# A change to a kernel

A Trainium2 kernel in raw Bass. Each change is traced through the code before it is run; then its result is given, and at the end why.

## The inputs

The reference program's inputs, by name, type and shape:

~~~text
L0_attn_x: float32 [1, 2048, 128]
L0_attn_ln1_w: float32 [128]
L0_attn_mu_r: float32 [128]
L0_attn_mu_k: float32 [128]
L0_attn_mu_v: float32 [128]
L0_attn_mu_w: float32 [128]
L0_attn_mu_g: float32 [128]
L0_attn_Wr: float32 [128, 128]
L0_attn_Wk: float32 [128, 128]
L0_attn_Wv: float32 [128, 128]
L0_attn_Wg: float32 [128, 128]
L0_attn_Wo: float32 [128, 128]
L0_attn_w0: float32 [128]
L0_attn_wA: float32 [128, 64]
L0_attn_wB: float32 [64, 128]
L0_attn_u: float32 [16, 8]
L0_attn_gn_w: float32 [16, 8]
L0_attn_gn_b: float32 [16, 8]
L0_attn_ln2_w: float32 [128]
L0_attn_ffn_w1: float32 [128, 512]
L0_attn_ffn_w2: float32 [512, 128]
L0_ffn_w_switch: float32 [128, 8]
L0_ffn_b_switch: float32 [8]
L0_ffn_w1: float32 [8, 128, 512]
L0_ffn_b1: float32 [8, 512]
L0_ffn_w2: float32 [8, 512, 128]
L0_ffn_b2: float32 [8, 128]
L0_c: float32 [1, 128]
L0_wmod: float32 [128, 768]
L1_attn_in_proj_w: float32 [512, 128]
L1_attn_conv_w: float32 [256, 1, 4]
L1_attn_conv_b: float32 [256]
L1_attn_x_proj_w: float32 [296, 256]
L1_attn_dt_proj_w: float32 [256, 8]
L1_attn_dt_proj_b: float32 [256]
L1_attn_A_log: float32 [256, 16]
L1_attn_D_param: float32 [256]
L1_attn_out_proj_w: float32 [128, 256]
L1_ffn_gate_w: float32 [16, 128]
L1_ffn_expert_bias: float32 [16]
L1_ffn_w_gate: float32 [16, 128, 128]
L1_ffn_w_up: float32 [16, 128, 128]
L1_ffn_w_down: float32 [16, 128, 128]
L1_ffn_shared_gate_w: float32 [128, 128]
L1_ffn_shared_up_w: float32 [128, 128]
L1_ffn_shared_down_w: float32 [128, 128]
L1_c: float32 [1, 128]
L1_wmod: float32 [128, 768]
~~~

## The kernel

This version passes the check below. Parts that the changes do not touch are left out, as marked.

~~~python
import itertools
from contextlib import ExitStack
import concourse.bass as bass
from concourse import mybir
P = 128
T = 2048
N = 512
NCH = T // N
WD_AT = 38600
ARENA_W = WD_AT + 3 * 17 * P
NT = T // P
H, DK = 16, 8
# ... lines 13 to 19 left out
NS = 16
DI = 2
KC = 4
DTR = 8
E1, TOPK = 16, 8
NQ = NCH * NS
TURNS = NCH * (E1 + 1)
LAG = 4
LAST = NCH - 1
SIDE_STEPS = {"y_copy": ["y_copy_0", "y_copy_1"], "gated": ["gated_0", "gated_1"], "rsF": ["lnF", "rsF"], "turned": ["g_turned"]}
def chain(engine, names, first=NS):
    return [((i + 1) * first + at, name, i) for i in range(LAST) for at, name in names if (engine, name, i) not in (("pe", "g_router", 1), ("act", "g_act", 1))]
def by_turn(*parts):
    table = {}
    for q, name, i in sorted(itertools.chain(*parts), key=lambda item: item[0]):
        table.setdefault(q, []).append((name, i))
    return table
SIDE_AT = {
    "pe": by_turn(chain("pe", [(5, "m_half"), (6, "m_out"), (7, "centre_x"), (8, "centreF"), (9, "varF"), (13, "g_router")]),
                  [(18, "Du0", 1), (19, "Du1", 1), (34, "Du0", 2), (50, "Du0", LAST), (51, "Du1", LAST)],
                  [(62, "g_router", 1), (45, "g_turn", 0), (NQ + 9, "g_turn", 1), (NQ + 15, "g_turn", 2), (NQ + 28, "g_turn", LAST)],
                  [(NQ + 8, "m_half", LAST), (NQ + 8, "m_out", LAST), (NQ + 11, "centreF", LAST), (NQ + 13, "varF", LAST), (NQ + 17, "g_router", LAST)]),
    "act": by_turn(chain("act", [(2, "y_copy"), (6, "gam"), (7, "sqF"), (9, "rsF"), (11, "modF"), (12, "g_act"), (12, "x_hi")]),
                   [(63, "g_act", 1), (46, "turned", 0), (NQ + 10, "turned", 1), (NQ + 16, "turned", 2), (NQ + 29, "turned", LAST)],
                   [(NQ + 11, "sqF", LAST), (NQ + 14, "rsF", LAST), (NQ + 16, "modF", LAST), (NQ + 18, "g_act", LAST), (NQ + 19, "x_hi", LAST)]),
    "dve": by_turn(chain("dve", [(10, "normF")]), [(NQ + 5, "gated", LAST), (NQ + 9, "x_mamba", LAST), (NQ + 15, "normF", LAST)],
                   [(start + k // pace, f"gating{k}", i) for i, (start, pace) in enumerate(((28, 1), (NQ + 1, 4), (NQ + 6, 1), (NQ + 20, 1))) for k in range(4)]),
    "pool": by_turn(chain("pool", [(1, "gated"), (7, "x_mamba"), (12, "x_lo")]), [(NQ + 20, "x_lo", LAST)]),
}
def side_names(name, i):
    if name.startswith("gating"):
        return G_LAST if name[-1] == "0" and i == LAST else G_STEPS[int(name[-1])]
    if name == "g_act" and i < LAST:
        return ["g_act", "g_one"]
    return SIDE_STEPS.get(name, [name])
TURN_BANK = (2, 3, 1, 1)
GATE_BANK = (1, 0, 1, 3)
TAKEN = -2.7182817e38
LAG_E = 4
H_PARTS = LAG_E + 1
W_SLOTS = 7
H_RING = 3
WD_PARTS, WD_STEP = 9, 6
WD_FIRST = 2
SPLIT_AT = {18 + 4 * k: k for k in range(WD_FIRST, WD_PARTS)}
RAW_AT = {24 + 4 * k: k + 2 for k in range(WD_FIRST, WD_PARTS - 2)}
CARRY_TURNS = 2
GATE_PE = {1: [("gate0", 1)], 2: [("gate1", 1)], 3: [("gate0", 2)], 4: [("gate1a", 2)], 5: [("gate1", 2)],
           6: [("gate0a", 3)], 7: [("gate0", 3)], 8: [("gate1a", 3)], 9: [("gate1", 3)],
           10: [("z0", 2)], 11: [("z1", 2)], 12: [("z0", 3)], 13: [("z1", 3)], 14: [("z0", 1)], 15: [("z1", 1)]}
GATE_ACT = {1: ("gate", 0, 1), 2: ("gate", 1, 1), 3: ("gate", 0, 2), 5: ("gate", 1, 2), 7: ("gate", 0, 3), 9: ("gate", 1, 3),
            10: ("z", 0, 2), 11: ("z", 1, 2), 12: ("z", 0, 3), 13: ("z", 1, 3), 14: ("z", 0, 1), 15: ("z", 1, 1)}
STEP_POOL = {4: ("dtg_0", 1), 6: ("dtg_1", 1), 8: ("du_0", 1), 10: ("du_1", 1), 12: ("z0_full", 2), 14: ("z1_full", 2), 15: ("z0_full", 3), 16: ("z1_full", 3),
             17: ("dtg_0", 2), 20: ("dtg_1", 2), 21: ("du_0", 2), 24: ("du_1", 2), 25: ("z0_full", 1), 28: ("z1_full", 1),
# ... lines 74 to 90 stand in the diff
    return next((p for p in range(q - 1, -1, -1) if b_bank(p) == b_bank(q) and p not in POOL_DBU), None)
ROUTE_SCALE = 2.826
VEC = ["ln1_w", "mu_r", "mu_k", "mu_v", "mu_w", "mu_g", "w0", "u", "gn_w", "gn_b", "ln2_w",
       "c0", "c1", "b_rows", "eps5", "eps6", "two", "one", "x_low", "x_sign", "w_low", "w_sign",
       "dt_b0", "dt_b1", "D0", "D1", "cb0", "cb1"] + [f"cw{c}_{j}" for c in range(DI) for j in range(KC)] + \
    [f"A{c}_{n}" for c in range(DI) for n in range(NS)]
CORE = {"centre": P, "mean": P, "eye": P}
CST = {"head_sum": P, "gn_mean": P, "gn_centre": P, "reduce": 2 * 32, "spread": DK * P}
CSTB = {"iota": E0 * CAP, "tri": P, "ones": P, "rank": NT * E0, "seg": NT * E0, "iota_p": E0, "b_switch": NT * E0,
        "w_switch": E0, "b1": E0 * NF, "b2": E0 * P}
WC = {"diag": DI * P, "in": 2 * DI * P, "xp": DI * (DI * P + 3 * 2 * NS + 3 * DTR), "dtp": DI * P, "out": DI * P, "gate": E1, "g_bias": NT // NCH * E1}
BC3 = 3 * 2 * NS
XPW = DI * P + 3 * 2 * NS + 3 * DTR
DT3 = slice(BC3, BC3 + 3 * DTR)
WA = {"Wr": P, "Wk": P, "Wv": P, "Wg": P, "Wo": P, "wA": LORA, "wB": P, "w1": F, "w2": F}
def columns(widths):
    at, out = 0, {}
    for name, w in widths.items():
        out[name] = (at, w)
        at += w
    return out, at
def each_chunk(*steps):
    return [(s, i) for i in range(NCH) for s in steps]
def layernorm(k):
    return ([(f"centre{k}", i) for i in range(NCH)] + [(f"var{k}", i) for i in range(NCH)],
            [(f"sq{k}", i) for i in range(NCH)] + each_chunk(f"ln{k}", f"rs{k}"),
            each_chunk(f"norm{k}", f"mod{k}"))
def rmsnorm(k):
    return (each_chunk(f"ms{k}"), [(f"sq{k}", i) for i in range(NCH)] + each_chunk(f"ln{k}", f"rs{k}"),
            each_chunk(f"norm{k}"))
ORDER = [0, 2, 4, 6, 1, 3, 5, 7]
NR = NCH * DK
LAG_R = 9
KV_AHEAD = 4
CENTRE_BANK, VAR_BANK, SUM_BANK = (1, 2, 6, 0), (4, 5, 7, 3), (0, 1, 0, 3)
SILU_FROM = 24
FIRST_MIX = {"v": 0, "lora_a": 1, "k": 2}
MIXED = {"v": ("Wv", "mu_v"), "lora_a": ("wA", "mu_w"), "k": ("Wk", "mu_k"), "r": ("Wr", "mu_r"), "g": ("Wg", "mu_g")}
PROJECT_AT = {24: [("g", 0)], 25: [("g", 1)], 26: [("head_ruk", 3)], 28: [("g", 2)], 30: [("g", 3)]}
COPY_AT = {25: [("g_silu", 0)], 26: [("g_silu", 1), ("gn_gates", 0)], 28: [("gn_gates", 1)], 29: [("g_silu", 2)], 30: [("gn_gates", 2)], 31: [("g_silu", 3)]}
RUK_AT, BONUS_AT, V_LO_AT, SUM_AT = {22: 3}, {27: 3}, {}, {2 * DK - 1: 0, 3 * DK - 1: 1, NR - 2: 2}
for _j in range(LAST):
    _q, _late = _j * DK, int(_j == 0)
    PROJECT_AT.update({_q + _late: [("v", _j + 1)], _q + 2 + _late: [("lora_a", _j + 1)], _q + 3 + _late: [("k", _j + 1)], _q + 4 + _late: [("lora_b", _j + 1)],
                       _q + 6: [("r", _j + 1)], _q + 7: [("head_ruk", _j)]})
    COPY_AT.update({_q + 1 + _late: [("v_copy", _j + 1), ("v_hi", _j + 1)], _q + 3 + _late: [("lora_tanh", _j + 1)], _q + 4 + _late: [("k_copy", _j + 1)],
                    _q + 5 + _late: [("w_exp", _j + 1), ("decay", _j + 1)], _q + 7: [("r_copy", _j + 1)]})
    RUK_AT[_q + 2 + 2 * _late], BONUS_AT[_q + 7], V_LO_AT[_q + 1 + _late] = _j, _j, _j + 1
PROJECT_AT[2], COPY_AT[3] = [("r", 0)], [("r_copy", 0)]
PROJECT_BANK = {("v", 0): (6, ("lnA", 2)), ("lora_a", 0): (7, ("lnA", 3)), ("k", 0): (4, ("mod_copy", 0)), ("lora_b", 0): (5, ("mod_copy1", 0)), ("r", 0): (1, ("lnB", 1)),
                ("v", 1): (3, ("lnB", 3)), ("v", 2): (3, ("r_copy", 1)), ("v", 3): (3, ("r_copy", 2)),
# ... lines 142 to 151 left out
def sequences():
# ... lines 153 to 232 left out
        [("h_turned", 2), ("h_turned", 3)], one("slot_row", "scale_row", "buf0"), [("e_relu", 1)])
    add(dve, ln_dve, one(*R_STEPS[:8]), [("h_turned_lo", 0)], one(*R_STEPS[8:]))
    for t in range(NT):
        if t % 4 == 2 and t < NT - 4:
            dve.append(("h_turned_lo", t // 4 + 1))
        dve.append(("onehot", t))
        if t in SCALE_STEPS:
            dve.append((SCALE_STEPS[t], 0))
    add(dve, one("buf1"), [("e_relu", 0)])
    for e in range(E0):
        pe += [("e_down", e)] + ([("e_up", e + 2)] if e + 2 < E0 else []) + [(f"combine{j}", 0) for j in COMBINE_AFTER.get(e, ())]
        act += [("y_hi", e)] + ([("e_relu", e + 2)] if e + 2 < E0 and e + 2 not in RELU_DVE else [])
        dve += [(f"place{(3 * e + j) % E0}", (3 * e + j) // E0) for j in range(2)] + [("y_sum", e), (f"place{(3 * e + 2) % E0}", (3 * e + 2) // E0)] + \
            ([("e_relu", e + 2)] if e + 2 in RELU_DVE else []) + [("y_lo", e)]
    combine = lambda i: [(f"combine{e}", i) for e in range(E0)]
    places = lambda i: [(f"place{e}", i) for e in range(E0)]
    xb, z = (lambda i: [("xb0", i), ("xb1", i)]), (lambda i: [("z0", i), ("z1", i)])
    sums = lambda i: [("moe_sum", i), ("moe_scaled", i)]
    conv = lambda c, i: [(f"conv{c}_{j}", i) for j in range(KC - 1)]
    ln_rs, xb_copy = (lambda i: [("lnE", i), ("rsE", i)]), (lambda i: [("xb0_copy", i), ("xb0_scaled", i), ("xb1_copy", i), ("xb1_scaled", i)])
    u, z_silu, dt = (lambda i: [("u0", i), ("u1", i)]), (lambda i: [("z0_silu", i), ("z1_silu", i)]), (lambda i: [("dt0", i), ("dt1", i)])
    raw, sp = (lambda i: [("bc_hi", i), ("dt_hi", i)]), (lambda i: [("sp_0", i), ("sp_1", i)])
    add(pe, [(f"combine{j}", 0) for j in range(E0 - 2, E0)], combine(1), [("centreE", 0)], combine(2), [("varE", 0), ("centreE", 1)], combine(3), [("varE", 1)], xb(0),
        [("centreE", 2), ("varE", 2)], xb(1), [("centreE", 3), ("varE", 3)], xb(2), xb(3),
        [("bc", 0), ("gate0", 0), ("bc", 1), ("gate1", 0), ("z0", 0), ("bc", 2), ("z1", 0)], dt(0), [("bc", 3)], dt(1), dt(2), dt(3))
    add(act, one("a_exp"), [("sqE", 0)], ln_rs(0), [("sqE", 1), ("modE", 0)], ln_rs(1), xb_copy(0), [("sqE", 2), ("modE", 1)], ln_rs(2), xb_copy(1), [("sqE", 3), ("modE", 2)], ln_rs(3),
        [("modE", 3)], u(0), one("dt_w_hi"), xb_copy(2), raw(0), u(1), xb_copy(3), [("gate0_tanh", 0)], raw(1), u(2), [("gate1_tanh", 0), ("z0_silu", 0)], raw(2),
        [("z1_silu", 0)], u(3), one("bc_mid"), sp(0), sp(1), sp(2), sp(3))
    norm_e = lambda i: [("normE", i)]
    rest = lambda i: [("bc_r1", i), ("dt_parts", i)]
    add(dve, [("kept_x", 0), ("kept_x", 1)], sums(0), places(3), one("xb_zero"), [("kept_x", 2)], sums(1), norm_e(0), [("kept_x", 3)], sums(2), norm_e(1), sums(3), conv(0, 0), norm_e(2), conv(1, 0), norm_e(3),
        conv(0, 1), conv(1, 1), one("dt_w"), conv(0, 2), rest(0), conv(1, 2), conv(0, 3), rest(1), conv(1, 3), one("a_neg", "st_zero"), rest(2), [("dt_hi", LAST), ("dt_parts", LAST)],
        [("dtg_0", 0), ("dtg_1", 0), ("bc_hi", LAST), ("bc_r1", LAST), ("dbu0", 0)])
    for k in range(WD_FIRST):
        add(pool, [("w_hi", k), ("w_lo", k)])
    add(pool, each_chunk("x_moe"), [("bc_lo", 0), ("du_0", 0), ("du_1", 0)])
    def side_add(engine, q):
        for name, j in SIDE_AT[engine].get(q, ()):
            engines[engine].extend((step, j) for step in side_names(name, j))
    def y_names(q):
        j, y = divmod(q - LAG, NS)
        return ([("Du1", 2)] if (j, y) == (2, 0) else []) + [(f"y{y}_{c}", j) for c in range(DI)]
    for q in range(NQ + TURNS + LAG_E):
        i, n = divmod(q, NS)
        m = q - NQ
        mi, e = divmod(m, E1 + 1)
        if q < NQ:
            decs = [(f"dec{n}_0", i), (f"dec{n}_1", i)]
            act += decs
            if q in MID_AT:
                act.append(("bc_mid", MID_AT[q]))
            if n == 1 and 1 < q and i <= LAST:
# ... lines 285 to 291 stand in the diff
                pe += [("Du0", 0), ("Du1", 0)]
        else:
            side_add("pe", q)
            if 0 < m < TURNS:
                pe += ([(f"hg{e}", mi)] if m in LATE[2:] else []) + [(f"hu{e}", mi)]
        if m == 0:
            pe += [("hg0", 0)] + y_names(q) + [("hg2", 0)] + y_names(q + 1) + [("hu0", 0)]
        elif LAG <= q < NQ + LAG - 1:
            pe += y_names(q + (m > 0))
        if m >= LAG_E:
            pe.append((f"hd{(m - LAG_E) % (E1 + 1)}", (m - LAG_E) // (E1 + 1)))
        if LAG <= q and q in GATE_PE:
            pe += GATE_PE[q]
        if q < NQ:
            side_add("pe", q)
        if q in GATE_ACT:
            kind, c, j = GATE_ACT[q]
            act += [(f"gate{c}_tanh", j), (f"gate{c}_two", j)] if kind == "gate" else [(f"z{c}_tanh", j), (f"z{c}_half", j), (f"z{c}_one", j)]
        side_add("act", q)
        if q in SPLIT_AT:
            act.append(("w_hi", SPLIT_AT[q]))
            pool.append(("w_lo", SPLIT_AT[q]))
        if q in EARLY_AT:
            j, early = divmod(EARLY_AT[q], E1 + 1)
            pe.append((f"hg{early}", j))
            act.append((f"hg_copy{early}", j))
        if 0 <= m < TURNS:
            act.append((f"silu{e}", mi))
        if 1 <= m <= TURNS:
            act.append((f"h_hi{(m - 1) % (E1 + 1)}", (m - 1) // (E1 + 1)))
        if q + 1 < NQ and q + 1 not in POOL_DBU:
            dve.append((f"dbu{(q + 1) % NS}", (q + 1) // NS))
        if q < NQ:
            dve += [(f"st{n}_0", i), (f"st{n}_1", i)]
            if q in BY_POOL:
                pool.append((f"dbu{BY_POOL[q] % NS}", BY_POOL[q] // NS))
            pool.append((f"sc{n}", i))
            if q in STEP_POOL:
                pool.append(STEP_POOL[q])
            if q in LO_AT:
                pool.append(("bc_lo", LO_AT[q]))
        side_add("dve", q)
        side_add("pool", q)
        if 0 <= m < TURNS:
            dve += [(f"hh{e}", mi)] + ([(f"hw{e}", mi)] if e < E1 else [])
            pool.append((f"h_lo{e}", mi))
            if mi and e == LAG_E + 1:
                dve.append(("x_out", mi - 1))
    dve.append(("x_out", NCH - 1))
    return {"pe": pe, "act": act, "dve": dve, "pool": pool}
SCALE_AT = NT - 5
# ... lines 343 to 349 left out
def build(nc, X_in, vec_in, core_in, cst_in, wA_in, wmod_in, cstB_in, wB1_in, wB2_in, wC_in, sel_in, wD_in, out):
# ... lines 351 to 363 left out
    wc_at, wc_n = columns(WC)
    ctx = ExitStack()
    with ctx:
# ... lines 367 to 380 left out
        c_rows_kept, b_rows_kept, b_loaded = map(sem, ["c_rows_kept", "b_rows_kept", "b_loaded"])
# ... lines 382 to 386 left out
        def upto(step, i=0):
            engine, n = count[step, i]
            return finished[engine], n
# ... lines 390 to 406 left out
        wC = sb("wC", [P, wc_n])
# ... lines 408 to 411 left out
        ASIDE = sb("aside", [P, 2 * N])
# ... lines 413 to 418 left out
        with nc.sbuf_tensor("arena", [P, WD_AT], f32) as ARENA:
# ... lines 420 to 430 left out
        def area(at, n):
            if at >= WD_AT:
                return over_arena(f"area{at}", at, n, f32)
            return ARENA[:, at:at + n]
# ... lines 435 to 446 left out
        def WC_(name):
            a, w = wc_at[name]
            return wC[:, a:a + w]
        wd_flat = over_arena("wD", WD_AT, 3 * (E1 + 1) * P, f32r)
        SV = T + 1
        S = area(0, DK * SV).rearrange("p (v t) -> p v t", v=DK)
        H1 = wC[:, 0:T + 1]
        M0 = area(2 * 2052, T)
        at = DK * SV
        HLN, M2, K, R, DEC, V, G = (area(at + j * T, T) for j in range(7))
        at += 7 * T
        PR = area(at, 8 * N).rearrange("p (s t) -> p s t", s=8)
        v_parts = over_arena("v_parts", WD_AT, 2 * T, f32r).rearrange("p (s t) -> p s t", s=2)
        KVX = over_arena("kv_aside", WD_AT + 2 * T, 2 * N, f32).rearrange("p (s t) -> p s t", s=2)
        WP = over_arena("folded", WD_AT + 2 * T + 2 * N, 4 * P + LORA, f32)
        wp_at = {name: (k * P, wa_at[w][1]) for k, (name, w) in enumerate((n, MIXED[n][0]) for n in ("v", "k", "r", "g", "lora_a"))}
        TA = over_arena("lora_tanh", WD_AT + 2 * T + 2 * N + 4 * P + LORA, N, f32)
# ... lines 464 to 466 left out
        f_x_parts = over_arena("f_x_parts", WD_AT + 4 * F, 2 * T, f32r).rearrange("p (s t) -> p s t", s=2)
# ... lines 468 to 470 left out
        wA = area(at, wa_n)
        cst = area(at + wa_n, cst_n)
        f_w_parts = [F_W_HI[:], over_arena("f_w_lo", at + wa_at["w1"][0], 2 * F, f32r)]
        spread_r = over_arena("spread_r", at + wa_n + cst_at["spread"][0], DK * P, f32r)
        assert at + wa_n + cst_n <= WD_AT, at + wa_n + cst_n
        wmod = area(4 * 2052, 2 * 6 * P).rearrange("p (l k) -> p l k", l=2)
        cstB = area(0, cb_n)
        assert cb_n <= 2780
        place_at = (4100, WD_AT - E0 * N - 104, DK * SV + 3 * T)
        PTS = [over_arena(f"place{k}", at_k, E0 * N, f32r).rearrange("p (e t) -> p e t", e=E0) for k, at_k in enumerate(place_at)]
        WB = area(8200, 8192)
# ... lines 482 to 485 left out
        HT = over_arena("h_turned", WD_AT, 2 * T, f32r).rearrange("p (s t) -> p s t", s=2)
        OH1 = over_arena("onehot", WD_AT + 2 * T, T, f32r).rearrange("p (s c) -> p s c", s=2)
        YB = over_arena("y", WD_AT, 2 * E0 * P, f32r).rearrange("p (s e m) -> p s e m", s=2, e=E0)
        Y32 = area(33000, 2 * P).rearrange("p (s m) -> p s m", s=2)
        at = DK * SV + 7 * T
        BUF = area(at, E0 * CAP)
        HS = area(at + 1024, 2 * N).rearrange("p (s f t) -> p s f t", s=2, f=NF)
        small = lambda k: area(2780 + k * P, P)
        TOKEN_ROW = [small(k)[0:NT] for k in (7, 8)]
        small3 = lambda k: small(k).rearrange("p (t e) -> p t e", e=E0)
        tiny = lambda k: area(at + 3072 + k * NT, NT)
        ST = area(0, ST_RING * N).rearrange("p (k t) -> p k t", k=ST_RING)
        te_at, xbp_at, wide_at = 8200, 12296, 16400
        assert te_at + 2 * T <= xbp_at and xbp_at + DI * (T + 3) <= wide_at
        TE = area(te_at, T)
        HC = over_arena("layer_in", WD_AT + 2 * T, T, f32)
        tanh_at = [te_at + (2 + c) * N for c in range(DI)] + [WD_AT + E0 * 2 * P + k * N for k in range(4)]
        assert tanh_at[-1] + N <= WD_AT + 2 * T
        ZT = {(c, i): over_arena(f"z_tanh{c}_{i}", tanh_at[2 * (i - 1) + c], N, f32) for i in range(1, NCH) for c in range(DI)}
        XBP = area(xbp_at, DI * (T + 3)).rearrange("p (c t) -> p c t", c=DI)
        at = wide_at
        U, Z, DTG, DU = (area(at + j * DI * T, DI * T).rearrange("p (c t) -> p c t", c=DI) for j in range(4))
        at += 4 * DI * T
        ring = lambda buf, s: buf.rearrange("p (s t) -> p s t", s=s)
        CBR = ring(area(at, C_RING * N), C_RING)
        DBU = ring(area(at + C_RING * N, DBU_RING * N), DBU_RING)
        assert at + (C_RING + DBU_RING) * N <= WD_AT
        WM = 3 * (E1 + 1)
        whi_at = ST_RING * N
        prc_at = whi_at + WM * P
        raw_at = prc_at + PR_RING * N
        assert raw_at + 2 * WD_STEP * P <= wide_at
        PRC = ring(area(prc_at, PR_RING * N), PR_RING)
        WRAW = ring(area(raw_at, 2 * WD_STEP * P), 2)
        R1 = area(place_at[0], T)
        DT_HI, DT_X, DT_WHI, DT_W = (over_arena(name, at_k, n, f32r)[DT3] for name, at_k, n in
                                     (("dt_hi", place_at[0], T), ("dt_x", wide_at + 4 * DI * T + C_RING * N, T), ("dt_w_hi", 2780, DI * P), ("dt_w", WD_AT + 3 * T, DI * P)))
        SPR0 = area(te_at, DI * N).rearrange("p (c t) -> p c t", c=DI)
        def step_size(c, i):
            return SPR0[:, c, :] if i == 0 else ch(DU[:, c, :], i)
        def dt_bank(c, i):
            return bank(0) if (c, i) == (1, LAST) else half(c, i)
        HD, TF = Z[:, 0, :], Z[:, 1, :]
        x_parts = over_arena("x_parts", wide_at, 2 * T, f32r).rearrange("p (s t) -> p s t", s=2)
        w_parts = [w.rearrange("p (k m) -> p k m", k=WM) for w in (over_arena("w_hi", whi_at, WM * P, f32r), wd_flat)]
        first_parts = W_FIRST[:].rearrange("p (s k m) -> p s k m", s=2, m=P)
        first_raw = W_FIRST_RAW[:].rearrange("p (s k m) -> p s k m", s=2, m=P)[:, 1]
        DBU_POOL = area(WD_AT, DI * N).rearrange("p (c t) -> p c t", c=DI)
        def weights(part, k):
            return first_parts[:, part, k, :] if k < WD_FIRST * WD_STEP else w_parts[part][:, k, :]
        def dbu_at(q):
            return DBU_POOL if q in POOL_DBU else DBU[:, dbu_slot(q):dbu_slot(q) + DI, :]
        at = 16400 + 3 * DI * T
        rings_at = wide_at + 4 * DI * T
        tail_at = rings_at + (C_RING + DBU_RING) * N
        assert tail_at + N <= WD_AT
        chunk_of = lambda buf, c, i: buf[:, c, i * N:(i + 1) * N]
        slot_at = lambda buf, c, i: wide_at + (2 if buf is DTG else 3) * DI * T + c * T + i * N
        H_HI = [over_arena(f"h_hi{r}", a, N, f32r) for r, a in enumerate([0, N, 2 * N, 3 * N, slot_at(DU, 1, LAST)])]
        H_LO = [over_arena(f"h_lo{r}", a, N, f32r) for r, a in enumerate([4 * N, 5 * N, 6 * N, 7 * N, slot_at(DTG, 1, LAST)])]
# ... lines 546 to 553 stand in the diff
        raw_part = lambda k: WRAW[:, k % 2, 0:(wd_part(k).stop - wd_part(k).start) * P].rearrange("p (k m) -> p k m", m=P)
        DIAG = lambda c: WC_("diag")[:, c * P:(c + 1) * P]
        GAM = lambda i: ch(DTG[:, 0, :], i)
        WEIGHT = lambda i: TF[:, i * N + 128:i * N + 192]
        LEFT = lambda i: TF[:, i * N + 192:i * N + 256]
        INVERSE = lambda i: TF[:, i * N + 256:i * N + 260]
        SELECT = lambda i: TF[:, i * N + 320:i * N + 384]
        row_at = [raw_at + k * N for k in range(3)] + [rings_at + k * N for k in range(W_SLOTS - 3)]
        ROW = [area(a, N) for a in row_at]
        WT = [area(a, N)[0:E1] for a in (tail_at, prc_at, prc_at + N, prc_at + 2 * N)]
        hd_bank = lambda i: 2 * (i % 2)
        def gate_bank(i, lo, hi):
            return bank(GATE_BANK[i])[:, lo:hi]
        def scores(i, k):
            return gate_bank(i, 64 * k, 64 * (k + 1))
        def ch(buf, i, off=0):
            return buf[:, i * N + off:(i + 1) * N + off]
        def half(h, i, rows=P):
            return ps[0:rows, (4 * h + i) * N:(4 * h + i + 1) * N]
        def bank(b, lo=0, hi=P):
            return ps[lo:hi, b * N:(b + 1) * N]
        modcol = lambda layer, k: mod[:, 6 * layer + k:6 * layer + k + 1]
        SA, CA, GA, SB_, CB, GB = range(6)
        block = ctx.enter_context(nc.Block())
        def bcast(col2, e):
            return col2.unsqueeze(2).to_broadcast([P, col2.shape[1], e])
        def expert_b1(e, f):
            a = cb_at["b1"][0] + e * NF + f
            return cstB[:, a:a + 1]
        @block.sync
        def _(sp):
            sp.dma_start(core[:], core_in).then_inc(core_loaded, 16)
            for i in range(NCH):
                sp.dma_start(ch(X, i), ch(X_in, i)).then_inc(x_loaded[i], 16)
                if i == 0:
                    sp.dma_start(vec[:], vec_in).then_inc(vec_loaded, 16)
            sp.dma_start(wmod, wmod_in).then_inc(wmod_loaded, 16)
            sp.dma_start(cst, cst_in).then_inc(cst_loaded, 16)
            sp.dma_start(wA, wA_in).then_inc(wa_loaded, 16)
            sp.dma_start(sel[:], sel_in).then_inc(wc_loaded, 16)
            sp.wait_ge(*upto("prod7", NCH - 1))
            sp.wait_ge(*upto("o", NCH - 1))
            sp.dma_start(cstB, cstB_in).then_inc(cstb_loaded, 16)
            sp.dma_start(w1B, wB1_in).then_inc(wb_loaded, 16)
            sp.dma_start(w2B, wB2_in).then_inc(wb_loaded, 16)
            for k in range(WD_FIRST):
                sp.dma_start(first_raw[:, wd_part(k), :], wD_in[:, wd_part(k), :]).then_inc(wd_loaded[k], 16)
            sp.wait_ge(*upto("g", LAST))
            sp.dma_start(wC[:], wC_in).then_inc(wc_loaded, 16)
            for k, (row, dst, landed) in enumerate((("slot_row", SLB, slots_loaded), ("scale_row", SCB, scales_loaded))):
                sp.wait_ge(*upto(row))
                sp.dma_start(token_rows[k].rearrange("c (t p) -> (c t) p", p=P), TOKEN_ROW[k]).then_inc(token_kept, 16)
                sp.wait_ge(token_kept, 16 * (k + 1))
                for i in range(NCH):
                    sp.dma_start(ch(dst, i), token_rows[k][i:i + 1, :].partition_broadcast(P)).then_inc(landed[i], 16)
            def keep_c_rows(i):
                sp.wait_ge(*upto("bc_r1", i))
                sp.dma_start(c_rows[i * NS:(i + 1) * NS, :], ch(R1, i)[NS:2 * NS]).then_inc(c_rows_kept, 16)
# ... lines 612 to 618 stand in the diff
            def c_row(q):
                i = q // NS
                if q % NS == 0:
                    sp.wait_ge(c_rows_kept, 16 * (i + 1))
                if q >= C_RING:
                    sp.wait_ge(*turn("sc{}", q - C_RING))
                sp.dma_start(CBR[:, q % C_RING, :], c_rows[q:q + 1, :].partition_broadcast(P)).then_inc(c_loaded[q % C_RING], 16)
            def raw_weights(k):
                if k >= WD_FIRST + 2:
                    sp.wait_ge(*upto("w_lo", k - 2))
                sp.dma_start(raw_part(k), wD_in[:, wd_part(k), :]).then_inc(wd_loaded[k], 16)
            keep_c_rows(0)
            for q in range(C_RING):
                c_row(q)
            b_row(next(iter(POOL_DBU)))
            for i in range(1, NCH):
                keep_c_rows(i)
            sp.wait_ge(*upto(f"conv1_{KC - 2}", NCH - 1))
            for k in range(WD_FIRST, WD_FIRST + 2):
                raw_weights(k)
            for q in range(C_RING, NQ):
                c_row(q)
                if q - C_RING in B_ROW_AT:
                    b_row(B_ROW_AT[q - C_RING])
                if q in RAW_AT:
                    raw_weights(RAW_AT[q])
            def store(i):
                sp.wait_ge(*upto("x_out", i))
                sp.dma_start(out[:, i * N:(i + 1) * N], X[:, i * N:(i + 1) * N]).then_inc(out_stored, 16)
            def weight_row(i, e):
                r = i * E1 + e
                if e == 0:
                    sp.wait_ge(*upto("g_turned", i))
                    sp.dma_start(rows[i * E1:(i + 1) * E1, :], WT[i]).then_inc(rows_kept, 16)
                    sp.wait_ge(rows_kept, 16 * (i + 1))
                if r == 0:
                    sp.wait_ge(*upto("w_lo", WD_PARTS - 1))
                elif r == 3:
                    sp.wait_ge(*upto(f"sc{NS - 1}", NCH - 1))
                if r >= W_SLOTS:
                    sp.wait_ge(*upto(f"hw{(r - W_SLOTS) % E1}", (r - W_SLOTS) // E1))
                sp.dma_start(ROW[r % W_SLOTS], rows[i * E1 + e:i * E1 + e + 1, :].partition_broadcast(P)).then_inc(row_loaded[r % W_SLOTS], 16)
            for i in range(NCH):
                for e in range(E1):
                    if i and e == E1 - 4:
                        store(i - 1)
                    weight_row(i, e)
            store(NCH - 1)
            sp.wait_ge(out_stored, 16 * NCH)
        @block.tensor
        def _(pe):
# ... lines 670 to 878 left out
            def in_proj(step, col0, i, bank_read):
                a = wc_at["in"][0] + col0
                for c in range(DI):
                    pe.wait_ge(*upto(bank_read[c], i))
                    mm(half(1 - c, i), wC[:, a + c * P:a + (c + 1) * P], ch(HC, i), start=True, stop=True).then_inc(*done(f"{step}{c}", i))
# ... lines 884 to 911 left out
            def z(c):
                a = wc_at["in"][0] + (DI + c) * P
                pe.wait_ge(*upto(f"gate{c}_tanh", 0))
                mm(half(c, 0), wC[:, a:a + P], ch(HC, 0), start=True, stop=True).then_inc(*done(f"z{c}", 0))
# ... lines 916 to 937 left out
            def gates(q):
                for step, i in GATE_PE.get(q, ()):
                    if step[0] == "z":
# ... lines 941 to 944 left out
                        a = wc_at["in"][0] + DI * P
                        mm(bank(2 + c), wC[:, a + c * P:a + (c + 1) * P], ch(HC, i), start=True, stop=True).then_inc(*done(step, i))
# ... lines 947 to 974 left out
            def out_product(c, i, step):
                a = wc_at["out"][0] + c * P
                pe.wait_ge(*upto(f"gated_{c}", i))
                mm(bank(2 * (i % 2)), wC[:, a:a + P], ch(U[:, c, :], i), start=(c == 0), stop=(c == DI - 1)).then_inc(*done(step, i))
# ... lines 979 to 990 left out
            def var_f(i):
                pe.wait_ge(*upto("sqF", i))
                mm(bank(2 * (i % 2)), CORE_("mean"), ch(TF, i), start=True, stop=True).then_inc(*done("varF", i))
            def g_router(i):
# ... lines 995 to 997 left out
                for t in range(NT // NCH):
                    last = mm(scores(i, 1)[:, t * E1:(t + 1) * E1], HD[:, (4 * i + t) * P:(4 * i + t + 1) * P], WC_("gate"), start=True, stop=True)
# ... lines 1000 to 1004 left out
                elif i == 1:
                    pe.wait_ge(*upto("gated_1", LAST))
                elif i == 2:
                    pe.wait_ge(*upto("g_w", 1))
                else:
                    pe.wait_ge(*upto("g_turned", i - 1))
                for t in range(NT // NCH):
                    last = nc.tensor.transpose(bank(TURN_BANK[i], 0, E1)[:, t * P:(t + 1) * P], WEIGHT(i)[:, t * E1:(t + 1) * E1], CORE_("eye"))
                last.then_inc(*done("g_turn", i))
            side = {"Du0": lambda i: d_u(0, i), "Du1": lambda i: d_u(1, i), "m_half": m_half, "m_out": m_out, "centre_x": centre_x, "centreF": centre_f, "varF": var_f, "g_router": g_router, "g_turn": g_turn}
            def side_work(q):
                for name, j in SIDE_AT["pe"].get(q, ()):
                    side[name](j)
            def product(out, k, x, wait_lo, start=True, stop=True):
                for wp, xp, last in ((0, 0, False), (1, 0, False), (0, 1, True)):
                    if last and wait_lo:
                        pe.wait_ge(*upto(*wait_lo))
                    r = mm(out, weights(wp, k), x[xp], start=start and (wp, xp) == (0, 0), stop=stop and last)
                return r
            def down(m):
                i, e = divmod(m, E1 + 1)
                if e == 0:
                    pe.wait_ge(*(upto("x_out", i - 2) if i >= 2 else upto("lnF", LAST) if i else upto("g_w", 1)))
                pe.wait_ge(*upto(f"h_hi{e}", i))
                product(bank(hd_bank(i)), 3 * e + 2, [H_HI[m % H_PARTS], H_LO[m % H_PARTS]], (f"h_lo{e}", i),
                        start=(e == 0), stop=(e == E1)).then_inc(*done(f"hd{e}", i))
            def gate_product(m):
                i, e = divmod(m, E1 + 1)
                pe.wait_ge(*upto("x_lo", i))
                if m in EARLY:
                    k, b = EARLY.index(m), 5
                    pe.wait_ge(*upto("w_lo", part_of(3 * e)))
                    pe.wait_ge(*(expert("hg_copy{}", EARLY[k - 1]) if k else turn("dbu{}", ONE_BANK - 1)))
                else:
                    k = LATE.index(m)
                    b = 5 - k % 2
                    if k == 0:
                        pe.wait_ge(*upto("w_lo", WD_PARTS - 1))
                        pe.wait_ge(*expert("hg_copy{}", EARLY[-1]))
                    elif k == 1:
                        pe.wait_ge(*turn("dbu{}", NQ - 1))
                    else:
                        pe.wait_ge(*expert("silu{}", LATE[k - 2]))
                product(bank(b), 3 * e, [ch(x_parts[:, p, :], i) for p in range(2)], None).then_inc(*done(f"hg{e}", i))
            def up_product(m):
                i, e = divmod(m, E1 + 1)
                pe.wait_ge(*(weighted(m - 2) if m >= 2 else upto(f"st{NS - 1}_{m}", NCH - 1)))
                product(bank(6 + m % 2), 3 * e + 1, [ch(x_parts[:, p, :], i) for p in range(2)], None).then_inc(*done(f"hu{e}", i))
            def spread_b(q):
                i, n = divmod(q, NS)
                if q >= 2:
# ... lines 1056 to 1069 stand in the diff
                if q == 0:
                    d_u(0, 0)
                    d_u(1, 0)
                side_work(q)
                if q in EARLY_AT:
                    gate_product(EARLY_AT[q])
            side_work(NQ)
            gate_product(0)
            y_sum(NQ - LAG)
            gate_product(2)
            y_sum(NQ - LAG + 1)
            up_product(0)
            for m in range(1, TURNS + LAG_E):
                side_work(NQ + m)
                if m in LATE[2:]:
                    gate_product(m)
                if m < TURNS:
                    up_product(m)
                if m < LAG - 1:
                    y_sum(NQ + m + 1 - LAG)
                if m >= LAG_E:
                    down(m - LAG_E)
        @block.scalar
        def _(act):
            A = nc.scalar.activation
            def square_of(step, src, dst, waits, i):
                for w in waits:
                    act.wait_ge(*upto(w, i))
                A(ch(dst, i), src, ACT.Square).then_inc(*done(step, i))
            def square(step, src, dst, waits):
                for i in range(NCH):
                    square_of(step, src(i), dst, waits, i)
            def rsqrt_of(k, h, buf, eps, waits, i):
                for w in waits:
                    act.wait_ge(*upto(w, i))
                A(ch(buf, i), half(h, i), ACT.Ln, bias=eps).then_inc(*done(f"ln{k}", i))
                act.wait_ge(*upto(f"ln{k}", i))
                A(ch(buf, i), ch(buf, i), ACT.Exp, scale=-0.5).then_inc(*done(f"rs{k}", i))
            def rsqrt(k, h, buf, eps, waits):
                for i in range(NCH):
                    rsqrt_of(k, h, buf, eps, waits, i)
            def evict(step, h, dst, func, waits, rows=P, scale=1.0):
                for i in range(NCH):
                    for w in waits:
                        act.wait_ge(*upto(w, i))
                    A(ch(dst, i)[0:rows], half(h, i, rows), func, scale=scale).then_inc(*done(step, i))
            nc.scalar.preload_act_table_set("natural_log_exp_and_others")
            act.wait_ge(vec_loaded, 16)
            A(mtmp[:, 0:2], vec[:, VEC.index("c0"):VEC.index("c1") + 1], ACT.Exp, scale=-1.0).then_inc(*done("c_exp"))
            square("sqA", lambda i: half(0, i), T1, ["centreA"])
            rsqrt("A", 1, T1, col("eps5"), ["varA"])
# ... lines 1121 to 1312 left out
            def gate_tanh(c, i):
                act.wait_ge(*upto(f"gate{c}", i))
                A(ch(DTG[:, c, :], i), half(c, 0) if i == 0 else bank(2 + c), ACT.Tanh, scale=0.5).then_inc(*done(f"gate{c}_tanh", i))
                if i:
                    act.wait_ge(*upto(f"gate{c}_tanh", i))
                    A(ch(DTG[:, c, :], i), ch(DTG[:, c, :], i), ACT.Identity, bias=col("two")).then_inc(*done(f"gate{c}_two", i))
# ... lines 1319 to 1348 left out
            def sq_f(i):
                act.wait_ge(*upto("centreF", i))
                A(ch(TF, i), bank(2 * (i % 2) + 1), ACT.Square).then_inc(*done("sqF", i))
            def rs_f(i):
# ... lines 1353 to 1355 left out
                A(ch(TF, i), bank(2 * (i % 2)), ACT.Ln, bias=col("eps5")).then_inc(*done("lnF", i))
                act.wait_ge(*upto("lnF", i))
                A(ch(TF, i), ch(TF, i), ACT.Exp, scale=-0.5).then_inc(*done("rsF", i))
# ... lines 1359 to 1367 left out
            def mod_f(i):
                act.wait_ge(*upto("normF", i))
                A(ch(HD, i), ch(HD, i), ACT.Identity, scale=modcol(1, CB), bias=modcol(1, SB_)).then_inc(*done("modF", i))
# ... lines 1371 to 1378 left out
            def x_hi(i):
                act.wait_ge(*upto("modF", i))
                A(ch(x_parts[:, 0, :], i), ch(HD, i), ACT.Copy).then_inc(*done("x_hi", i))
            act.wait_ge(*upto("a_neg"))
            def decays(q):
# ... lines 1384 to 1387 left out
                for c in range(DI):
# ... lines 1389 to 1392 left out
                    A(bank(6 + c), ch(DTG[:, c, :], i), ACT.Exp,
# ... lines 1394 to 1403 left out
            def split(k):
                act.wait_ge(wd_loaded[k], 16)
                if k == WD_FIRST:
                    act.wait_ge(*upto("bc_lo", LAST))
# ... lines 1408 to 1422 left out
            def gate_copy(m):
# ... lines 1424 to 1426 left out
                if k in GAM_SLOT:
                    act.wait_ge(*upto("x_mamba", GAM_SLOT[k]))
                A(GATED[k], bank(5), ACT.Copy).then_inc(*done(f"hg_copy{e}", i))
            for q in range(NQ):
                decays(q)
                side_work(q)
                if q in EARLY_AT:
                    gate_copy(EARLY_AT[q])
# ... lines 1435 to 1443 left out
            for q in range(TURNS):
                i, e = divmod(q, E1 + 1)
                side_work(NQ + q)
                if q in EARLY:
                    gate = GATED[EARLY.index(q)]
# ... lines 1449 to 1460 left out
        def _(dve):
# ... lines 1462 to 1760 left out
            for c in range(DI):
                dve.wait_ge(*upto(f"sp_{c}", 0))
                stt(ch(DTG[:, c, :], 0), ch(DTG[:, c, :], 0), 2.0, step_size(c, 0), ALU.add, ALU.mult).then_inc(*done(f"dtg_{c}", 0))
            ts(ch(BC, LAST), half(1, LAST, BC3), col("b_rows")[0:BC3], None, ALU.mult).then_inc(*done("bc_hi", LAST))
            bc_r1(LAST)
            def dbu(q):
# ... lines 1767 to 1770 left out
                r = DVE_TURNS.index(q)
                if r >= DBU_RING // DI:
                    dve.wait_ge(*turn("st{}_1", DVE_TURNS[r - DBU_RING // DI]))
                tt(dbu_at(q), bank(b_bank(q)).unsqueeze(1).to_broadcast([P, DI, N]), DU[:, :, i * N:(i + 1) * N],
# ... lines 1775 to 1778 left out
            def norm_f(i):
                dve.wait_ge(*upto("rsF", i))
                tt(ch(HD, i), bank(2 * (i % 2) + 1), ch(TF, i), ALU.mult).then_inc(*done("normF", i))
# ... lines 1782 to 1802 left out
            best8 = lambda i: TF[:, i * N + 264:i * N + 296].rearrange("p (t k) -> p t k", k=8)
# ... lines 1804 to 1835 left out
            for q in range(NQ):
                if q + 1 in DVE_TURNS:
# ... lines 1838 to 1844 left out
            for q in range(TURNS):
# ... lines 1846 to 1852 left out
                gate = GATED[EARLY.index(q)] if q in EARLY else SG[LATE.index(q) % 2]
# ... lines 1854 to 1863 left out
        def _(pool):
# ... lines 1865 to 1935 left out
            def bc_lo(i):
                pool.wait_ge(*upto("bc_mid", i))
                nc.gpsimd.tensor_tensor(ch(BC, i)[0:32], ch(R1, i)[0:32], ch(BC, i)[0:32], ALU.subtract).then_inc(*done("bc_lo", i))
            def dtg(c, i):
                pool.wait_ge(*upto(f"gate{c}_two", i))
                mul(ch(DTG[:, c, :], i), ch(DTG[:, c, :], i), step_size(c, i)).then_inc(*done(f"dtg_{c}", i))
            def du(c, i):
# ... lines 1943 to 1945 left out
                mul(ch(DU[:, c, :], i), ch(U[:, c, :], i), step_size(c, i)).then_inc(*done(f"du_{c}", i))
# ... lines 1947 to 1949 left out
            bc_lo(0)
# ... lines 1951 to 1967 left out
            def dbu(q):
                i, n = divmod(q, NS)
                j = list(POOL_DBU).index(q)
                pool.wait_ge(b_loaded, 16 * (j + 1))
                pool.wait_ge(*upto("du_1", i))
                if j:
                    pool.wait_ge(*turn("st{}_1", list(POOL_DBU)[j - 1]))
                mul(DBU_POOL, B_ROW[:].unsqueeze(1).to_broadcast([P, DI, N]), DU[:, :, i * N:(i + 1) * N]).then_inc(*done(f"dbu{n}", i))
            def x_lo(i):
                pool.wait_ge(*upto("x_hi", i))
                nc.gpsimd.tensor_tensor(ch(x_parts[:, 1, :], i), ch(HD, i), ch(x_parts[:, 0, :], i).bitcast(f32), ALU.subtract).then_inc(*done("x_lo", i))
# ... lines 1979 to 1986 left out
            for q in range(NQ):
# ... lines 1988 to 1998 left out
                if q in LO_AT:
                    bc_lo(LO_AT[q])
# ... lines 2001 to 2012 left out
def kernel(**inputs):
# ... lines 2014 to 2043 left out
    wC = np.concatenate([wc[n] for n in WC], 1)
# ... lines 2045 to 2075 left out
    c = {"iota": row(1 + np.arange(E0 * CAP)), "tri": np.triu(np.ones((P, P))) - 1, "ones": np.ones((P, P)),
         "rank": row(np.tile(E0 - experts, NT)), "seg": row(np.tile(np.arange(NT) > 0, E0)),
         "iota_p": slots, "b_switch": row(np.tile(F0["b_switch"], NT)), "w_switch": F0["w_switch"],
         "b1": F0["b1"].reshape(E0, NF, P).transpose(2, 0, 1).reshape(P, -1), "b2": row(F0["b2"].reshape(-1))}
# ... lines 2080 to 2085 left out
    arrays = {"x": x, "vec": vec, "core": core, "cst": cst, "wA": wA, "wmod": wmod, "cstB": cstB, "wB1": w1B, "wB2": w2B, "wC": wC,
# ... lines 2087 to 2095 left out
~~~

## The check

Each version is built for the chip and then run in the instruction-level simulator with its race detector on. The run must end, and the outputs must be finite and agree with the reference within bounds. A version can fail by a data race, a semaphore race, a deadlock, NaN or inf, wrong values, a read of memory that it has not written, or a refusal by the build. The simulator fills memory that was never written with NaN and refuses most reads of bytes that still belong to an earlier tile.

## Change 1, to the kernel above

~~~diff
--- before.py
+++ after.py
@@ -74,17 +74,19 @@
              29: ("dtg_0", 3), 32: ("dtg_1", 3), 36: ("du_0", 3), 40: ("du_1", 3)}
 MID_AT, LO_AT = {0: 1, 1: 2, 2: 3}, {3: 1, 5: 2, 7: 3}
 C_RING, DBU_RING, PR_RING, ST_RING = 4, 6, 2 * LAG, 8
-EARLY_AT = {32: 1, 33: 3, 35: 5, 36: 7, 42: 9, 43: 11, 47: 13, 48: 18, 49: 20, 51: 15, 52: 22, 58: 24, 59: 26, 60: 28, 62: 30, 63: 32}
+EARLY_AT = {32: 1, 33: 3, 35: 5, 36: 7, 42: 9, 43: 11, 44: 6, 46: 8, 47: 13, 48: 18, 49: 20, 50: 10, 51: 15, 52: 22, 53: 12, 54: 24, 55: 26, 56: 28, 57: 14, 58: 30, 59: 32, 60: 19, 61: 23}
 EARLY = list(EARLY_AT.values())
 LATE = [m for m in range(TURNS) if m not in EARLY]
-GAM_SLOT = {3: 0, 10: 1, 15: 2}
+GAM_SLOT = {3: 0, 11: 1, 22: 2}
 ONE_BANK = 30
-POOL_DBU = {7: 4, 13: 10, 19: 14, 27: 23, 37: 33, 52: 48, 57: 54, 61: 58}
+POOL_DBU = {5: 2, 47: 43, 52: 48, 56: 53, 59: 56, 62: 59}
 BY_POOL = {ahead: q for q, ahead in POOL_DBU.items()}
-B_ROW_AT = {4: 13, 10: 19, 14: 27, 23: 37, 33: 52, 48: 57, 54: 61}
+B_ROW_AT = {2: 47, 43: 52, 48: 56, 53: 59, 56: 62}
 DVE_TURNS = [q for q in range(NQ) if q not in POOL_DBU]
 def dbu_slot(q):
     return DI * ((DVE_TURNS.index(q) - len(DVE_TURNS) + 1) % (DBU_RING // DI))
+def rows_at(q):
+    return [p for p in DVE_TURNS if p > 1 and q == (p - 1 if p <= ONE_BANK else p)]
 def b_bank(q):
     return 4 + q % 2 if q < ONE_BANK else 4
 def b_before(q):
@@ -285,7 +287,7 @@
                 act.append((f"carry{NS // CARRY_TURNS - 1}", i - 1))
             elif n % CARRY_TURNS == 1 and n > 1 and i < LAST:
                 act.append((f"carry{n // CARRY_TURNS - 1}", i))
-            pe += [("b0", 0), ("b1", 0)] if q == 0 else [(f"b{n}", i)] if q > 1 and q not in POOL_DBU else []
+            pe += [("b0", 0), ("b1", 0)] if q == 0 else [(f"b{p % NS}", p // NS) for p in rows_at(q)]
             if q < LAG:
                 pe += GATE_PE.get(q, [])
             if q == 0:
@@ -546,8 +548,12 @@
         SG = [DBU[:, k, :] for k in (2, 3)]
         HW = [DBU[:, 4, :], DBU[:, 5, :], chunk_of(DU, 0, LAST)]
         assert len(H_HI) == len(H_LO) == H_PARTS and len(HW) == H_RING
-        GATED = [chunk_of(DU, 0, 0), chunk_of(DU, 1, 0), chunk_of(DTG, 1, 0), chunk_of(DTG, 0, 0), chunk_of(DU, 0, 1), chunk_of(DU, 1, 1), chunk_of(DTG, 1, 1),
-                 ASIDE[:, 0:N], ASIDE[:, N:2 * N], HD[:, 0:N], chunk_of(DTG, 0, 1), TF[:, 0:N], chunk_of(DU, 0, 2), chunk_of(DU, 1, 2), chunk_of(DTG, 1, 2), chunk_of(DTG, 0, 2)]
+        first_free = [area(whi_at + k * N, N) for k in range(3)] + [area(WD_AT + DI * N, N)]
+        dead_at = wc_at["out"][0] - 3 * N
+        dead = [wC[:, dead_at + k * N:dead_at + (k + 1) * N] for k in (1, 2, 0)]
+        GATED = [chunk_of(DU, 0, 0), chunk_of(DU, 1, 0), chunk_of(DTG, 1, 0), chunk_of(DTG, 0, 0), ASIDE[:, 0:N], ASIDE[:, N:2 * N]] + first_free + \
+                [chunk_of(DU, 0, 1), chunk_of(DTG, 0, 1), chunk_of(DU, 1, 1), chunk_of(DTG, 1, 1), HD[:, 0:N], TF[:, 0:N]] + dead + \
+                [chunk_of(DU, 0, 2), chunk_of(DU, 1, 2), chunk_of(DTG, 1, 2), chunk_of(DTG, 0, 2)]
         assert len(GATED) == len(EARLY)
         wd_part = lambda k: slice(k * WD_STEP, min((k + 1) * WD_STEP, WM))
         part_of = lambda k: k // WD_STEP
@@ -612,7 +618,7 @@
                 sp.dma_start(b_rows[i * NS:(i + 1) * NS, :], ch(R1, i)[3 * NS:4 * NS]).then_inc(b_rows_kept, 16)
             def b_row(q):
                 j = list(POOL_DBU).index(q)
-                sp.wait_ge(b_rows_kept, 16 * (q // NS + 1))
+                sp.wait_ge(b_rows_kept, 16 * NCH if j else 16)
                 if j:
                     sp.wait_ge(*turn("dbu{}", list(POOL_DBU)[j - 1]))
                 sp.dma_start(B_ROW[:], b_rows[q:q + 1, :].partition_broadcast(P)).then_inc(b_loaded, 16)
@@ -1056,14 +1062,13 @@
                     pe.wait_ge(*turn("dbu{}", b_before(q)))
                 mm(bank(b_bank(q)), sel[:, n, :], BC[:, i * N:(i + 1) * N], start=True, stop=True).then_inc(*done(f"b{n}", i))
             pe.wait_ge(*upto("sp_1", 1))
+            pe.wait_ge(*upto("bc_lo"))
             for q in range(NQ):
                 i, n = divmod(q, NS)
-                if n == 0:
-                    pe.wait_ge(*upto("bc_lo", i))
-                if q != 1 and q not in POOL_DBU:
-                    spread_b(q)
-                if q == 0:
-                    spread_b(1)
+                if q % NS == NS - 1 and i < LAST:
+                    pe.wait_ge(*upto("bc_lo", i + 1))
+                for p in range(2) if q == 0 else rows_at(q):
+                    spread_b(p)
                 if q >= LAG:
                     y_sum(q - LAG)
                 gates(q)
~~~

### Trace

**Step 1. Hunks in order.**
- Schedule tables: `EARLY_AT` grows from 16 to 23 gate products (bank 5). `GAM_SLOT`, `POOL_DBU`, `B_ROW_AT` change, and with them `DVE_TURNS`, `dbu_slot` and `LATE`. `rows_at` is new.
- `sequences`: the PE order of the `b` steps follows `rows_at`.
- `GATED`: new places `first_free` (arena) and `dead` (inside `wC`), in a new order.
- `b_row`: the `b_rows_kept` thresholds change.
- Tensor loop: `bc_lo` is awaited before the loop and at q%16 == 15; `spread_b` follows `rows_at`.

**Step 2. Counts and slots.** `EARLY` = 1,3,5,7,9,11,6,8,13,18,20,10,15,22,12,24,26,28,14,30,32,19,23, which is 23. `GATED` holds 6+4+6+3+4 = 23, so the assert holds. `GAM` is DTG row 0. Those chunks sit at indices 3, 11 and 22, exactly `{3: 0, 11: 1, 22: 2}`. `LATE` starts 0, 2, 4, 16, so the hard-coded `gate_product(0)` and `gate_product(2)` remain k=0 and k=1, and `LATE[2:]` begins at 4.

**Step 3. Are weights and inputs ready for each early product?** `w_lo` parts 2 to 8 come at q = 26, 30, 34, 38, 42, 46, 50. m=6 (q 44) needs part 3, m=8 (46) part 4, m=10 (50) part 5, m=15 (51) part 7, m=12 (53) part 6, m=14 (57) part 7, m=32 (e=15, q 59) part 7. All are queued earlier and awaited by `upto("w_lo", part_of(3 * e))`. Chunk 1 products start at q=48, after `x_lo` of chunk 1 at 44. Bank 5 is handed over by `hg_copy` of `EARLY[k - 1]`, and first by dbu 29, a DVE turn.

**Step 4. `first_free`.** `whi_at` = 4096. Weights below index 12 come from `first_parts`, so 12*128 = 1536 = 3*N columns of `w_hi` are unused: 4096..5632. The fourth is WD_AT+1024..1536; `DBU_POOL` ends at +1024 and `w_lo` starts at +1536. The ST ring ends at 4096 and the H rings lie below it or in chunk 3 of DU/DTG. Does R1 (4100..6148) still feed the row DMAs? The first copy there is at q=44. Part 2 of `w_hi`, at q=26, already begins at 5632 and overlaps R1's chunk 3, read by the last kept-row DMAs. `split` awaits `wd_loaded[k]` and, at `k == WD_FIRST`, `upto("bc_lo", LAST)`; only its copy is in left-out lines. The new writes follow that split on the same ACT queue, and `b_row(47)` also requires all 64 of `b_rows_kept`. Nothing printed contradicts the order.

**Step 5. `dead`.** Widths: diag 256, in 512, xp 2*(256+96+24) = 752, dtp 256. `out` starts at 1776, so `dead_at` = 240, which is 16 columns inside DIAG(1). Is diag dead? Slots 16, 17, 18 are 752..1264 (q 55), 1264..1776 (q 56), 240..752 (q 57). The last Du1 is `(51, "Du1", LAST)`. `gate_copy(14)` must await hg14, issued by PE at 57 after that product, and the Trainium skill (TensorE page) states that matmuls complete in program order. The "in" columns are last used at q=15, xp at q=9, and dtp in the opening phase. `out`, `gate`, `g_bias` lie above 1776. The overlap is harmless at q=57; at q=50 it would not be.

**Step 6. Other GATED reuse.** ASIDE moves from q 48/49 to 42/43; its earlier users are in left-out lines. HD chunk 0 is written at 53, after x_lo(0), g_router(0) at 29. TF chunk 0 is written at 54; PE reads `WEIGHT(0)` in g_turn at 45, and ACT's `turned` at 46 precedes the copy. DU chunk 2 is written at 58/59; its last dbu is 47, by Pool at 43, and dec 58 trails state 57. DTG chunk 2 at 60/61: last decay 47, and slot 22 awaits x_mamba(2), queued at 55.

**Step 7. Pool rows.** Pool makes dbu 5 at q=2, 47 at 43, 52 at 48, 56 at 53, 59 at 56, 62 at 59. SP loop trips: `b_row(47)` at 6, 52 at 47, 56 at 52, 59 at 57, 62 at 60. At trip 60, `c_row(60)` waits sc56 and `b_row(62)` waits dbu59, both queued on Pool before its q=59 work. dbu62 waits `st59_1`. DVE first does dbu60, needing b60 from PE q=60; PE's work before that needs sc55 and hg_copy 30 from ACT q=58, neither behind Pool's wait. dbu59 waits st56; dbu57 needs b57, past y_sum(52), centreF(2) and gate_product(28). These need sc52 and ACT work up to 55, all ahead. No cycle.

**Step 8. `b_rows_kept`.** For j=0 the wait is 16, and SP issues it before `keep_c_rows(1)`, so only one increment exists. Later waits are 64, the whole total, which no subset meets. The row of chunk 2 (q=47) is included. This closes the semaphore question for the new rows.

**Step 9. Cross waits of ACT on later PE turns.** ACT q=50 `y_copy(2)` waits y47, issued at PE 51. PE reaches y_sum(47) after gate_product(10), which needs only hg_copy 20 (ACT 49); gate_product(15), needing hg_copy 10, comes after y_sum. ACT 55 sqF waits centreF at PE 56, placed before gate_product(28). ACT 60 g_act(2) waits g_router at PE 61, again before gate_product(23). gate_product(19) at 60 needs ACT 59. All progress.

**Step 10. B products.** `rows_at(1)` = [2], `rows_at(4)` is empty, `rows_at(15)` = [16], `rows_at(29)` = [30], `rows_at(30)` is empty, `rows_at(31)` = [31], `rows_at(63)` = [63]. Row 16 reads BC chunk 1 at q=15, where `bc_lo(1)` is awaited; 32 and 48 are covered by the waits at 31 and 47. Bank reuse: b2 waits dbu0, b3 dbu1, b7 dbu3 (5 is Pool's), b30 dbu28, each by `turn("dbu{}", b_before(q))`. DVE runs each of these before it needs the new row. The list in `sequences` uses the same function, and y, gates and side keep their order.

**Step 11. DBU ring rotation.** `len(DVE_TURNS)` goes from 56 to 58, so dbu0 moves from slot 4 to slot 0, on top of `DT_X` chunks 0 and 1. Could dbu0 overwrite operands of dt? It reads b0 from PSUM; PE issues b0 after dt(3), and `pe.wait_ge(*upto("sp_1", 1))` stands between. The b0 wait itself is in left-out lines, but dbu0 needed it before too. At the end 63 takes 0, 61 takes 4, 60 takes 2. SG and HW reuse 2 to 5 after those states.

**Step 12. Order of split and copy.** SPLIT_AT and EARLY_AT coincide at 42, 46, 50. The coincidence at 42 existed already with the same order of appends, so the hidden call handles it in place.

**Step 13. Weighing.** No fault follows from the printed lines. The riskiest new access is the copy to wC 240..752 over DIAG(1), closed by `(51, "Du1", LAST)` against `57: 14` and the hg14 wait. Next are dbu0 over DT_X and first_free over R1. What remains is hidden: ASIDE's earlier use. The forecast is that the version should pass.

Verdict before the run: it passes the check (chance of passing: 82 in 100).

### Result

The version passed the check. It also gave the right result on a Trainium2 chip.

## Why change 1 passed

A near version failed with a semaphore race:

~~~text
SemaphoreRace: SP (I-114) waits for semaphore $124 b_rows_kept >= 48, which can be met by SP (I-97) (incremented it to 32), SP (I-100) (incremented it to 48) and also by SP (I-100) (incremented it to 48), SP (I-103) (incremented it to 64): on hardware the wait may pass after either.
~~~

From that version to this one:

~~~diff
--- before.py
+++ after.py
@@ -619,5 +619,5 @@
             def b_row(q):
                 j = list(POOL_DBU).index(q)
-                sp.wait_ge(b_rows_kept, 16 * (q // NS + 1))
+                sp.wait_ge(b_rows_kept, 16 * NCH if j else 16)
                 if j:
                     sp.wait_ge(*turn("dbu{}", list(POOL_DBU)[j - 1]))
~~~

The easiest place to break was `b_row(47)`. `B_ROW_AT` now maps 2 to 47, and the loop looks up `q - C_RING`, so SP reaches this fetch at trip 6. By then all four `keep_c_rows` calls have been issued, with four increments of 16 on `b_rows_kept`.

In the near version the wait was `16 * (q // NS + 1)`, which is 48 for row 47. The message names two sets of increments that can meet 48: I-97 with I-100, or I-100 with I-103. The kept-row DMAs of chunks 1 to 3 are not ordered among themselves. The Trainium skill (DMA page) says that completion is not FIFO per issuing engine, and that DMAs in flight on one semaphore can fill each other's count. So 48 does not prove that chunk 2's rows landed.

`16 * NCH if j else 16` holds because 64 is the full total, which no subset reaches. The first call (j = 0) waits for 16 while only `keep_c_rows(0)` has been issued.

The old formula also stood in the kernel before the change, where the first fetches for chunks 1 and 2 came at trips 14 and 27 (rows 19 and 37). The printed lines do not show what kept those waits clean.

The rule comes from the message and the skill page. The near version on a chip: not run.

The trace in hindsight. The forecast was right. Step 8 decided it: one increment exists at j = 0, and later waits ask for 64, "which no subset meets". Steps 2, 5 and 11 recount correctly: 23 entries, `dead_at` 240, 58 DVE turns with `dbu0` in slot 0.

Steps 6, 11 and 12 rested partly on left-out lines: the earlier users of ASIDE, the b0 wait, and the hidden call order. The pass shows no fault in these in the simulator, and the chip run gave right values, but neither shows the unseen lines.

To carry over. When a reordered schedule moves a DMA wait earlier, count how many increments of its semaphore are already issued there: unless something else orders those DMAs, the threshold must be the total of those, because a partial count does not say which DMAs landed.
